# Masked multi-head attention followed by a routed expert feed-forward layer

A Trainium2 kernel in raw Bass, and a series of changes to it. Each change is traced through the code, then its result is given.

For each of 16 batches the kernel projects `x`, splits the masked projection into three bf16 parts, and stacks those parts so that one matmul sums six partial products per score. A first score pass on the tensor engine gives row maxima through the vector engine; a second pass adds mask and maximum rows, and the scalar engine applies the exponential before the value product, the output projection and the routing logits. Rows of hidden state, gate and `x` go to `rows_dram`, and the vector engine, with matmuls on the tensor engine, sorts 2048 tokens into 23 expert tiles. GPSIMD then gathers each tile into a ring of `got` buffers, the tensor, scalar and vector engines run the expert on it, and GPSIMD scatters `y_sb` to the output. All five instruction streams are ordered by counting semaphores, with one semaphore per ring slot for transfers.

## The inputs

The reference program's inputs, by name, type and shape:

~~~text
x: float32 [16, 128, 256]
cond_2048: float32 [16, 256]
L0_cond_Wq: float32 [128, 128]
L0_cond_Wo: float32 [128, 128]
L0_ffn_router_w: float32 [8, 256]
L0_ffn_gate_w: float32 [8, 176, 256]
L0_ffn_up_w: float32 [8, 176, 256]
L0_ffn_down_w: float32 [8, 256, 176]
~~~

## The kernel

This version passes the check below.

~~~python
from contextlib import ExitStack
import numpy as np
import concourse.bass as bass
from concourse import mybir
F32 = mybir.dt.float32
BF16 = mybir.dt.bfloat16
I32 = mybir.dt.int32
U32 = mybir.dt.uint32
ALU = mybir.AluOpType
ACT = mybir.ActivationFunctionType
AX = mybir.AxisListType
P = 128
NEG = -1e30
NH = 8
DK = P // NH
SRING = 8
LEFT = (0, 1, 2, 0, 0, 1)
RIGHT = (0, 1, 0, 1, 2, 0)
ROWS = 6 * DK
ROW_MASK = ROWS
ROW_MAX = ROW_MASK + 1
ROWS2 = ROW_MAX + 2
NSTACK = 5
NPARTS = 4
NV = 3
NX = 6
NCOND = 4
def adaln_ffn(nc, x, cond, wqT, wvT, woT, routerT, guT, dnT, out):
    B, D, T = x.shape
    E = routerT.shape[1]
    I2 = guT.shape[2]
    I = I2 // 2
    IR = I - P
    NT = T // P
    VC = 2 * DK
    HG = P // VC
    NG = NH // HG
    TOK = B * D
    NS = TOK // P + E - 1
    HL = T + E
    LG = P
    GATE = HL
    XROW = HL + 1
    ROW = XROW + T
    CX = P + E
    HOT = 11
    assert D == P and NT == 2 and B == 16
    ctx = ExitStack()
    with ctx:
        def sb(name, shape, dt=F32):
            return ctx.enter_context(nc.sbuf_tensor(name, shape, dt))
        def sem(name):
            return ctx.enter_context(nc.semaphore(name))
        def sems(name, n):
            return [sem(f"{name}{i}") for i in range(n)]
        bank = [ctx.enter_context(nc.psum_tensor(f"bank{i}", [P, 512], F32)) for i in range(8)]
        Q, VM, POST, PV = 5, 6, 7, 4
        rows_dram = nc.dram_tensor("rows_dram", [TOK, ROW], F32, kind="Internal").ap()
        ident = sb("ident", [P, P])
        ident_b = sb("ident_b", [P, P], BF16)
        turn_rt = sb("turn_rt", [P, NT, CX])
        before = sb("before", [P, P], BF16)
        ones_b = sb("ones_b", [P, P], BF16)
        iota_col = sb("iota_col", [P, P], BF16)
        iota_e = sb("iota_e", [P, E], U32)
        iota_p = sb("iota_p", [P, B, NS], BF16)
        iota_b = sb("iota_b", [P, B, NS], BF16)
        iota_s = sb("iota_s", [P, B, NS], BF16)
        fill = sb("fill", [P, E, B])
        tile_e = sb("tile_e", [1, NS, E])
        wq_sb = sb("wq_sb", [P, P])
        wv_sb = sb("wv_sb", [P, P])
        wo_sb = sb("wo_sb", [P, P])
        gu_sb = sb("gu_sb", [P, NT, E, I2])
        dn_sb = sb("dn_sb", [P, E, T])
        dn2_sb = sb("dn2_sb", [IR, E, T])
        cond_sb = sb("cond_sb", [B, T])
        mask2 = sb("mask2", [B, 2, NH, T], BF16)
        cond_all = sb("cond_all", [P, NCOND, T])
        x_sb = sb("x_sb", [P, NX, T])
        q_sb = sb("q_sb", [P, 2, T])
        qm = sb("qm", [P, 2, T])
        rest = sb("rest", [P, 2, T])
        parts = sb("parts", [P, NPARTS, 3, T], BF16)
        stack = [sb(f"stack{r}", [P, 2, NH, T], BF16) for r in range(NSTACK)]
        v_sb = sb("v_sb", [P, NV, NT, NH, VC])
        row_max = sb("row_max", [P, 2, NT, NH])
        max_parts = sb("max_parts", [P, 2, NT, 2, NH], BF16)
        max_rows = sb("max_rows", [2 * NH, 2, T], BF16)
        probs = sb("probs", [P, NH, NT, T])
        pv_sb = sb("pv_sb", [P, NG, T])
        rsum = sb("rsum", [P, NT * NH])
        ctx_sb = sb("ctx_sb", [P, NT, P])
        cx_sb = sb("cx_sb", [P, HL])
        h_sb = sb("h_sb", [P, 3, XROW])
        top = sb("top", [P, 2, E])
        best = sb("best", [P, 2, E], U32)
        gap = sb("gap", [P, B])
        gap_e = sb("gap_e", [P, B])
        gap_1 = sb("gap_1", [P, B])
        onehot = sb("onehot", [P, B, E], BF16)
        earlier = sb("earlier", [P, B + 1, E], BF16)
        filled = sb("filled", [P, E, B])
        tiles = sb("tiles", [P, E])
        tiles_to = sb("tiles_to", [P, E])
        one_e = sb("one_e", [P, E])
        start = sb("start", [P, E])
        start_of = sb("start_of", [P, B, E])
        first_tile = sb("first_tile", [P, B])
        rank_of = sb("rank_of", [P, B, E])
        rank = sb("rank", [P, B])
        rank_i = sb("rank_i", [P, B], I32)
        hi_i = sb("hi_i", [P, B], I32)
        lo_i = sb("lo_i", [P, B], I32)
        rank_hi = sb("rank_hi", [P, B])
        hi = sb("hi", [P, B])
        lo = sb("lo", [P, B])
        lo_hot = sb("lo_hot", [P, B, P], BF16)
        hi_hot = sb("hi_hot", [P, B, NS], BF16)
        cols = sb("cols", [P, B, 2, NS], BF16)
        table = sb("table", [P, NS])
        token = sb("token", [P, NS])
        empty = sb("empty", [P, NS])
        take_i = sb("take_i", [P, NS], I32)
        put_i = sb("put_i", [P, NS], I32)
        expert_cmp = sb("expert_cmp", [1, NS, E])
        expert_f = sb("expert_f", [1, NS])
        expert_i = sb("expert_i", [1, NS], I32)
        got = [sb(f"got{r}", [P, ROW]) for r in range(SRING)]
        gotT = sb("gotT", [P, 2, NT, P])
        silu = sb("silu", [P, 2, I])
        act_sb = sb("act_sb", [P, 2, I])
        actT = sb("actT", [P, 2, NT, P])
        y_sb = [sb(f"y_sb{r}", [P, T]) for r in range(SRING)]
        consts_made = sem("consts_made")
        iotas_made = sem("iotas_made")
        rows_made = sem("rows_made")
        values_made = sem("values_made")
        turn_made = sem("turn_made")
        cond_in = sem("cond_in")
        cond_all_in = sems("cond_all_in", NCOND)
        x_in = sems("x_in", NX)
        wq_in = sem("wq_in")
        wv_in = sem("wv_in")
        wo_in = sem("wo_in")
        router_in = sem("router_in")
        experts_in = sem("experts_in")
        mask_made = sem("mask_made")
        x_out = sem("x_out")
        q_done = sem("q_done")
        q_copied = sem("q_copied")
        qm_made = sem("qm_made")
        part0_made = sem("part0_made")
        rest_made = sem("rest_made")
        parts_made = sem("parts_made")
        first_masked = sem("first_masked")
        first_hi = sem("first_hi")
        first_rest = sem("first_rest")
        first_parts = sem("first_parts")
        stack_in = sems("stack_in", NSTACK)
        mask_in = sems("mask_in", NSTACK)
        v_done = sem("v_done")
        v_copied = sem("v_copied")
        s1_done = sem("s1_done")
        max_done = sem("max_done")
        max_hi_made = sem("max_hi_made")
        max_lo_made = sem("max_lo_made")
        max_turned = sem("max_turned")
        max_copied = sem("max_copied")
        max_in = sems("max_in", 2)
        s2_done = sem("s2_done")
        exp_done = sem("exp_done")
        pv_done = sem("pv_done")
        pv_copied = sem("pv_copied")
        pvT_done = sem("pvT_done")
        recip_done = sem("recip_done")
        norm_done = sem("norm_done")
        cx_done = sem("cx_done")
        cx_copied = sem("cx_copied")
        h_done = sem("h_done")
        h_copied = sem("h_copied")
        h_out = sems("h_out", 3)
        top_made = sem("top_made")
        gap_made = sem("gap_made")
        best_made = sem("best_made")
        onehot_made = sem("onehot_made")
        gap_exp = sem("gap_exp")
        gap_added = sem("gap_added")
        gate_made = sem("gate_made")
        added = sem("added")
        route_step = sem("route_step")
        ranks_done = sem("ranks_done")
        cols_made = sem("cols_made")
        lo_made = sem("lo_made")
        lo_hot_made = sem("lo_hot_made")
        rest_hot_made = sem("rest_hot_made")
        table_done = sem("table_done")
        take_made = sem("take_made")
        put_made = sem("put_made")
        experts_found = sem("experts_found")
        got_in = sems("got_in", SRING)
        g_turned = sem("g_turned")
        g_copied = sem("g_copied")
        gu_done = sem("gu_done")
        silu_done = sem("silu_done")
        act_done = sem("act_done")
        a_turned = sem("a_turned")
        a_copied = sem("a_copied")
        dn_done = sem("dn_done")
        y_done = sem("y_done")
        y_out = sems("y_out", SRING)
        N_EXPERT_DMAS = 14
        STEPS = B + 4
        def there(b):
            return 0 <= b < B
        block = ctx.enter_context(nc.Block())
        @block.gpsimd
        def _(pool):
            g = nc.gpsimd
            g.memset(ident[:, :], 0.0).then_inc(consts_made, 1)
            pool.wait_ge(consts_made, 1)
            g.affine_select(out=ident[:, :], in_=ident[:, :], compare_op=ALU.not_equal, fill=1.0, base=0,
                            pattern=[[-1, P]], channel_multiplier=1).then_inc(consts_made, 1)
            g.memset(v_sb[:, :, :, :, :], 0.0).then_inc(values_made, 1)
            pool.wait_ge(values_made, 1)
            g.memset(v_sb[:, :, :, :, DK:DK + 1], 1.0).then_inc(values_made, 1)
            pool.wait_ge(consts_made, 2)
            g.tensor_copy(ident_b[:, :], ident[:, :]).then_inc(consts_made, 1)
            g.tensor_copy(turn_rt[:, 0, 0:P], ident[:, :]).then_inc(turn_made, 1)
            g.tensor_copy(turn_rt[:, 1, E:CX], ident[:, :]).then_inc(turn_made, 1)
            def make_parts(b):
                k, r = b % 2, b % NPARTS
                pool.wait_ge(q_copied, b)
                pool.wait_ge(cond_all_in[b % NCOND], 16 * (b // NCOND + 1))
                if b == 2:
                    pool.wait_ge(first_parts, 2)
                g.tensor_tensor(qm[:, k, :], q_sb[:, k, :], cond_all[:, b % NCOND, :], ALU.mult).then_inc(qm_made, 1)
                pool.wait_ge(qm_made, b)
                if b >= NPARTS:
                    old = b - NPARTS
                    pool.wait_ge(stack_in[old % NSTACK], 16 * 12 * (old // NSTACK + 1))
                g.tensor_copy(parts[:, r, 0, :], qm[:, k, :]).then_inc(part0_made, 1)
                pool.wait_ge(part0_made, b)
                g.tensor_tensor(rest[:, k, :], qm[:, k, :], parts[:, r, 0, :], ALU.subtract).then_inc(rest_made, 1)
                g.tensor_tensor(parts[:, r, 1, :], qm[:, k, :], parts[:, r, 0, :], ALU.subtract).then_inc(parts_made, 1)
                pool.wait_ge(rest_made, b)
                pool.wait_ge(parts_made, 2 * b - 1)
                g.tensor_tensor(parts[:, r, 2, :], rest[:, k, :], parts[:, r, 1, :], ALU.subtract).then_inc(parts_made, 1)
            def split_max(b):
                k = b % 2
                pool.wait_ge(max_done, NH * (b + 1))
                if b >= 2:
                    pool.wait_ge(max_turned, b - 1)
                g.tensor_copy(max_parts[:, k, :, 0, :], row_max[:, k, :, :]).then_inc(max_hi_made, 1)
                pool.wait_ge(max_hi_made, b + 1)
                g.tensor_tensor(max_parts[:, k, :, 1, :], row_max[:, k, :, :], max_parts[:, k, :, 0, :],
                                ALU.subtract).then_inc(max_lo_made, 1)
            def add_tokens(b):
                pool.wait_ge(onehot_made, b + 1)
                if b > 0:
                    pool.wait_ge(added, b)
                g.tensor_tensor(earlier[:, b + 1, :], earlier[:, b, :], onehot[:, b, :], ALU.add).then_inc(added, 1)
            def add_gap(b):
                pool.wait_ge(gap_exp, b + 1)
                g.tensor_scalar(gap_1[:, b:b + 1], gap_e[:, b:b + 1], 1.0, None, ALU.add).then_inc(gap_added, 1)
            def iota(ap, pattern, base=0, per_partition=0):
                g.iota(ap, pattern, base=base, channel_multiplier=per_partition,
                       allow_small_or_imprecise_dtypes=True).then_inc(iotas_made, 1)
            make_parts(1)
            make_parts(2)
            g.memset(one_e[:, :], 1.0).then_inc(iotas_made, 1)
            g.memset(earlier[:, 0, :], 0.0).then_inc(iotas_made, 1)
            iota(iota_e[:, :], [[1, E]])
            for s in range(STEPS):
                if there(s - 1):
                    split_max(s - 1)
                if there(s + 3):
                    make_parts(s + 3)
                if there(s - 4):
                    add_tokens(s - 4)
                    add_gap(s - 4)
                if s == 1:
                    g.memset(before[:, :], 1.0).then_inc(consts_made, 1)
                    g.memset(ones_b[:, :], 1.0).then_inc(consts_made, 1)
                    pool.wait_ge(consts_made, 5)
                    g.affine_select(out=before[:, :], in_=before[:, :], compare_op=ALU.is_gt, fill=0.0, base=0,
                                    pattern=[[1, P]], channel_multiplier=-1).then_inc(consts_made, 1)
                    iota(iota_col[:, :], [[1, P]])
                if s == 2:
                    iota(iota_p[:, :, :], [[0, B], [0, NS]], 0, 1)
                if s == 3:
                    iota(iota_b[:, :, :], [[1, B], [0, NS]], 1)
                if s == 4:
                    iota(iota_s[:, :, :], [[0, B], [1, NS]])
                if s == 5:
                    iota(fill[:, :, :], [[0, E], [P, B]])
                    iota(tile_e[:, :, :], [[1, NS], [0, E]])
                    pool.wait_ge(iotas_made, 9)
            pool.wait_ge(lo_made, 1)
            for b in range(HOT, B):
                g.tensor_scalar(lo_hot[:, b, :], iota_col[:, :], lo[:, b:b + 1], None, ALU.is_equal).then_inc(rest_hot_made, 1)
            for k in range(3):
                pool.wait_ge(h_out[k], 16 * len(range(k, B, 3)))
            pool.wait_ge(x_out, 16 * B)
            pool.wait_ge(take_made, 1)
            out_rows = out.rearrange("b d t -> (b d) t")
            for n in range(NS + SRING):
                c, m = n % SRING, n - SRING
                if m >= 0:
                    pool.wait_ge(y_done, m + 1)
                    if m == 0:
                        pool.wait_ge(put_made, 1)
                    g.indirect_dma_start(out_rows, bass.IndirectOffsetOnAxis(ap=put_i[:, m:m + 1], axis=0),
                                         y_sb[c][:, :], None, bounds_check=TOK - 1,
                                         oob_is_err=False).then_inc(y_out[c], 16)
                if n < NS:
                    g.indirect_dma_start(got[c][:, :], None, rows_dram[:, :],
                                         bass.IndirectOffsetOnAxis(ap=take_i[:, n:n + 1], axis=0)).then_inc(got_in[c], 16)
            for c in range(SRING):
                pool.wait_ge(y_out[c], 16 * len(range(c, NS, SRING)))
        def load_x(eng, b):
            if b >= NX:
                eng.wait_ge(v_done, b - NX + 1)
            eng.dma_start(x_sb[:, b % NX, :], x[b]).then_inc(x_in[b % NX], 16)
        def load_cond(eng, b):
            if b == NCOND:
                eng.wait_ge(first_masked, 1)
            elif b > NCOND:
                eng.wait_ge(qm_made, b - NCOND)
            eng.dma_start(cond_all[:, b % NCOND, :], cond[b:b + 1, :].to_broadcast([P, T])).then_inc(cond_all_in[b % NCOND], 16)
        def stack_part(eng, b, side, slot):
            part = (LEFT, RIGHT)[side][slot]
            eng.dma_start(stack[b % NSTACK][slot * DK:(slot + 1) * DK, side, :, :],
                          parts[:, b % NPARTS, part, :]).then_inc(stack_in[b % NSTACK], 16)
        def need_parts(eng, b):
            if b == 0:
                eng.wait_ge(first_parts, 2)
            else:
                eng.wait_ge(parts_made, 2 * b)
            if b >= NSTACK:
                eng.wait_ge(s2_done, NH * (b - NSTACK + 1))
        def stack_first(eng, side):
            eng.wait_ge(first_hi, 1)
            for slot in range(6):
                if (LEFT, RIGHT)[side][slot] == 0:
                    stack_part(eng, 0, side, slot)
            for part in (1, 2):
                eng.wait_ge(first_parts, part)
                for slot in range(6):
                    if (LEFT, RIGHT)[side][slot] == part:
                        stack_part(eng, 0, side, slot)
        @block.sync
        def _(sp):
            def read_mask(b):
                k = b % NSTACK
                if b == 0:
                    sp.wait_ge(mask_made, 2)
                if b < NSTACK:
                    sp.wait_ge(rows_made, b + 1)
                sp.dma_start(stack[k][ROW_MASK:ROW_MASK + 1, :, :, :], mask2[b:b + 1, :, :, :]).then_inc(mask_in[k], 16)
            def stack_parts(b):
                need_parts(sp, b)
                for slot in range(6):
                    stack_part(sp, b, 0, slot)
                for slot in range(2):
                    stack_part(sp, b, 1, slot)
            def write_row(b):
                sp.wait_ge(gate_made, b + 1)
                sp.dma_start(rows_dram[b * P:(b + 1) * P, 0:XROW], h_sb[:, b % 3, :]).then_inc(h_out[b % 3], 16)
            def write_x(b):
                sp.dma_start(rows_dram[b * P:(b + 1) * P, XROW:ROW], x[b]).then_inc(x_out, 16)
            def load_experts(i):
                if i < 8:
                    k, e = i // 4, i % 4 * 2
                    sp.dma_start(gu_sb[:, k, e:e + 2, :],
                                 guT[e:e + 2, k * P:(k + 1) * P, :].rearrange("e p i -> p e i")).then_inc(experts_in, 16)
                elif i < 12:
                    e = (i - 8) * 2
                    sp.dma_start(dn_sb[:, e:e + 2, :], dnT[e:e + 2, 0:P, :].rearrange("e i t -> i e t")).then_inc(experts_in, 16)
                else:
                    e = (i - 12) * 4
                    sp.dma_start(dn2_sb[:, e:e + 4, :], dnT[e:e + 4, P:I, :].rearrange("e i t -> i e t")).then_inc(experts_in, 16)
            for b in range(4):
                load_x(sp, b)
            stack_first(sp, 0)
            stack_parts(1)
            read_mask(0)
            read_mask(1)
            sp.dma_start(wo_sb[:, :], woT).then_inc(wo_in, 16)
            sp.dma_start(turn_rt[:, 0, P:CX], routerT[0:P, :]).then_inc(router_in, 16)
            sp.dma_start(turn_rt[:, 1, 0:E], routerT[P:2 * P, :]).then_inc(router_in, 16)
            for s in range(STEPS):
                if there(s + 2):
                    stack_parts(s + 2)
                    read_mask(s + 2)
                if there(s + 4):
                    load_x(sp, s + 4)
                    load_cond(sp, s + 4)
                if there(s - 5):
                    write_row(s - 5)
                if there(s - 2):
                    write_x(s - 2)
                if 0 <= s - 2 < N_EXPERT_DMAS:
                    load_experts(s - 2)
            write_row(B - 1)
        @block.tensor
        def _(pe):
            t_ = nc.tensor
            def project_q(b):
                pe.wait_ge(x_in[b % NX], 16 * (b // NX + 1))
                if b == 0:
                    pe.wait_ge(wq_in, 16)
                elif b == 1:
                    pe.wait_ge(first_masked, 1)
                else:
                    pe.wait_ge(q_copied, b - 1)
                t_.matmul(bank[Q][:, 0:T], wq_sb[:, :], x_sb[:, b % NX, :], start=True, stop=True).then_inc(q_done, 1)
            def project_v(b):
                if b == 0:
                    pe.wait_ge(wv_in, 16)
                else:
                    pe.wait_ge(max_copied, b)
                for k in range(NT):
                    mm = t_.matmul(bank[VM][:, T + k * P:T + (k + 1) * P], x_sb[:, b % NX, k * P:(k + 1) * P], wv_sb[:, :],
                                   start=True, stop=True)
                mm.then_inc(v_done, 1)
            def turn_max(b):
                pe.wait_ge(max_lo_made, b + 1)
                pe.wait_ge(v_copied, b + 1)
                if b == 0:
                    pe.wait_ge(consts_made, 3)
                to = bank[VM][:, :].bitcast(BF16)
                for q in range(NT):
                    mm = t_.transpose(to[0:2 * NH, q * P:(q + 1) * P],
                                      max_parts[:, b % 2, q, :, :].rearrange("p a h -> p (a h)"), ident_b[:, :])
                mm.then_inc(max_turned, 1)
            def scores_for_max(b, h):
                k, n = b % NSTACK, NH * b + h
                if h == 0:
                    pe.wait_ge(stack_in[k], 16 * 12 * (b // NSTACK + 1))
                if n >= 2:
                    pe.wait_ge(max_done, n - 1)
                for q in range(NT):
                    mm = t_.matmul(bank[h % 2][:, q * T:(q + 1) * T], stack[k][0:ROWS, 0, h, q * P:(q + 1) * P],
                                   stack[k][0:ROWS, 1, h, :], start=True, stop=True)
                mm.then_inc(s1_done, 1)
            def scores_for_exp(b, h):
                k, n = b % NSTACK, NH * b + h
                if h == 0:
                    pe.wait_ge(max_in[b % 2], 16 * (b // 2 + 1))
                    pe.wait_ge(mask_in[k], 16 * (b // NSTACK + 1))
                if n >= 2:
                    pe.wait_ge(exp_done, n - 1)
                for q in range(NT):
                    mm = t_.matmul(bank[2 + h % 2][:, q * T:(q + 1) * T], stack[k][0:ROWS2, 0, h, q * P:(q + 1) * P],
                                   stack[k][0:ROWS2, 1, h, :], start=True, stop=True)
                mm.then_inc(s2_done, 1)
            def apply_probs(b, g, k):
                if k == 0:
                    pe.wait_ge(exp_done, NH * b + HG * (g + 1))
                    if g == 0:
                        pe.wait_ge(v_copied, b + 1)
                        if b > 0:
                            pe.wait_ge(pv_copied, b)
                for c in range(HG):
                    mm = t_.matmul(bank[PV][c * VC:(c + 1) * VC, g * T:(g + 1) * T], v_sb[:, b % NV, k, HG * g + c, :],
                                   probs[:, HG * g + c, k, :], start=(k == 0), stop=(k == NT - 1))
                if k == NT - 1:
                    mm.then_inc(pv_done, 1)
            def turn_products(b):
                pe.wait_ge(pv_copied, b + 1)
                if b > 0:
                    pe.wait_ge(h_copied, b)
                for q in range(NT):
                    for g in range(NG):
                        mm = t_.transpose(bank[POST][:, (q * NG + g) * P:(q * NG + g + 1) * P],
                                          pv_sb[:, g, q * P:(q + 1) * P], ident[:, :])
                mm.then_inc(pvT_done, 1)
            def turn_context(b):
                pe.wait_ge(norm_done, b + 1)
                if b == 0:
                    pe.wait_ge(router_in, 32)
                    pe.wait_ge(turn_made, 2)
                for k in range(NT):
                    mm = t_.matmul(bank[POST][:, k * P:k * P + CX], ctx_sb[:, k, :], turn_rt[:, k, :],
                                   start=(k == 0), stop=(k == NT - 1), skip_group_check=True)
                mm.then_inc(cx_done, 1)
            def project_out(b):
                pe.wait_ge(cx_copied, b + 1)
                if b == 0:
                    pe.wait_ge(wo_in, 16)
                t_.matmul(bank[POST][:, 0:HL], wo_sb[:, :], cx_sb[:, :], start=True, stop=True).then_inc(h_done, 1)
            project_q(0)
            project_q(1)
            project_q(2)
            for s in range(STEPS):
                for h in range(NH):
                    if there(s):
                        scores_for_max(s, h)
                    if there(s - 2):
                        scores_for_exp(s - 2, h)
                    if h in (0, 1) and there(s - 3):
                        apply_probs(s - 3, 1, h)
                    if h == 2:
                        if there(s - 1):
                            turn_max(s - 1)
                        if there(s + 3):
                            project_q(s + 3)
                    if h == 3 and there(s - 3):
                        turn_products(s - 3)
                    if h == 4 and there(s):
                        project_v(s)
                    if h in (5, 6) and there(s - 2):
                        apply_probs(s - 2, 0, h - 5)
                    if h == 5 and there(s - 3):
                        turn_context(s - 3)
                    if h == 7 and there(s - 3):
                        project_out(s - 3)
            pe.wait_ge(added, B)
            pe.wait_ge(consts_made, 6)
            t_.matmul(bank[0][:, 0:B * E], before[:, :], onehot[:, :, :].rearrange("p b e -> p (b e)"), start=True, stop=False)
            t_.matmul(bank[0][:, 0:B * E], ones_b[:, :], earlier[:, 0:B, :].rearrange("p b e -> p (b e)"), start=False, stop=True)
            t_.matmul(bank[1][:, 0:E], ones_b[:, :], earlier[:, B, :], start=True, stop=True).then_inc(ranks_done, 1)
            pe.wait_ge(cols_made, 1)
            order = list(range(HOT, B)) + list(range(HOT))
            pe.wait_ge(rest_hot_made, B - HOT)
            for b in order:
                if b < HOT:
                    pe.wait_ge(lo_hot_made, b + 1)
                mm = t_.matmul(bank[2][:, 0:2 * NS], lo_hot[:, b, :], cols[:, b, :, :].rearrange("p a s -> p (a s)"),
                               start=(b == order[0]), stop=(b == order[-1]))
            mm.then_inc(table_done, 1)
            pe.wait_ge(experts_found, 1)
            pe.wait_ge(experts_in, 16 * N_EXPERT_DMAS)
            def expert_of(n):
                return pe.value_load(expert_i[0:1, n:n + 1], min_val=0, max_val=E - 1)
            def turn_got(n):
                c = n % SRING
                pe.wait_ge(got_in[c], 16 * (n // SRING + 1))
                if n > 0:
                    pe.wait_ge(g_copied, n)
                for k in range(NT):
                    at = k * (P + E)
                    mm = t_.transpose(bank[0][:, k * P:(k + 1) * P], got[c][:, at:at + P], ident[:, :])
                mm.then_inc(g_turned, 1)
            def gate_up(n, e):
                m2 = n % 2
                pe.wait_ge(g_copied, n + 1)
                if n >= 2:
                    pe.wait_ge(act_done, n - 1)
                for k in range(NT):
                    mm = t_.matmul(bank[1 + m2][:, 0:I2], gotT[:, m2, k, :],
                                   gu_sb[:, k, bass.ds(e, 1), :].rearrange("p a i -> p (a i)"),
                                   start=(k == 0), stop=(k == NT - 1))
                mm.then_inc(gu_done, 1)
            def turn_act(n):
                m2 = n % 2
                pe.wait_ge(act_done, n + 1)
                if n > 0:
                    pe.wait_ge(a_copied, n)
                t_.transpose(bank[3][:, 0:P], act_sb[:, m2, 0:P], ident[:, :])
                t_.transpose(bank[3][0:IR, P:2 * P], act_sb[:, m2, P:I], ident[:, :]).then_inc(a_turned, 1)
            def down(n, e):
                m2 = n % 2
                pe.wait_ge(a_copied, n + 1)
                if n >= 2:
                    pe.wait_ge(y_done, n - 1)
                t_.matmul(bank[4 + m2][:, 0:T], actT[:, m2, 0, :],
                          dn_sb[:, bass.ds(e, 1), :].rearrange("p a t -> p (a t)"), start=True, stop=False)
                t_.matmul(bank[4 + m2][:, 0:T], actT[0:IR, m2, 1, :],
                          dn2_sb[:, bass.ds(e, 1), :].rearrange("p a t -> p (a t)"),
                          start=False, stop=True).then_inc(dn_done, 1)
            experts = [expert_of(n) for n in range(NS)]
            for n in range(NS + 3):
                if n < NS:
                    turn_got(n)
                if n >= 1 and n - 1 < NS:
                    gate_up(n - 1, experts[n - 1])
                if n >= 2 and n - 2 < NS:
                    turn_act(n - 2)
                if n >= 3:
                    down(n - 3, experts[n - 3])
        @block.scalar
        def _(act):
            a = nc.scalar
            def copy_q(b):
                act.wait_ge(q_done, b + 1)
                if b >= 3:
                    act.wait_ge(qm_made, b - 2)
                a.copy(q_sb[:, b % 2, :], bank[Q][:, 0:T]).then_inc(q_copied, 1)
            def copy_v(b):
                act.wait_ge(v_done, b + 1)
                if b == 0:
                    act.wait_ge(values_made, 2)
                if b >= NV:
                    act.wait_ge(pv_done, NG * (b - NV + 1))
                a.copy(v_sb[:, b % NV, :, :, 0:DK],
                       bank[VM][:, T:2 * T].rearrange("p (k h c) -> p k h c", k=NT, h=NH)).then_inc(v_copied, 1)
            def exponential(b, h):
                act.wait_ge(s2_done, NH * b + h + 1)
                if h % HG == 0 and b > 0:
                    act.wait_ge(pv_done, NG * (b - 1) + h // HG + 1)
                a.activation(probs[:, h, :, :].rearrange("p k t -> p (k t)"), bank[2 + h % 2][:, 0:NT * T], ACT.Exp,
                             scale=float(DK) ** -0.5).then_inc(exp_done, 1)
            def copy_products(b):
                act.wait_ge(pv_done, NG * (b + 1))
                if b > 0:
                    act.wait_ge(pvT_done, b)
                a.copy(pv_sb[:, :, :].rearrange("p g t -> p (g t)"), bank[PV][:, :]).then_inc(pv_copied, 1)
            def copy_context(b):
                act.wait_ge(cx_done, b + 1)
                if b > 0:
                    act.wait_ge(h_done, b)
                a.copy(cx_sb[:, :], bank[POST][:, 0:HL]).then_inc(cx_copied, 1)
            def copy_hidden(b):
                act.wait_ge(h_done, b + 1)
                if b >= 3:
                    act.wait_ge(h_out[b % 3], 16 * (b // 3))
                a.copy(h_sb[:, b % 3, 0:HL], bank[POST][:, 0:HL]).then_inc(h_copied, 1)
            def exp_gap(b):
                act.wait_ge(gap_made, b + 1)
                a.activation(gap_e[:, b:b + 1], gap[:, b:b + 1], ACT.Exp).then_inc(gap_exp, 1)
            def write_max(b):
                k = b % 2
                act.wait_ge(max_copied, b + 1)
                act.dma_start(stack[b % NSTACK][ROW_MAX:ROW_MAX + 2, 1, :, :], max_rows[:, k, :]).then_inc(max_in[k], 16)
            act.dma_start(wq_sb[:, :], wqT).then_inc(wq_in, 16)
            load_cond(act, 0)
            load_cond(act, 1)
            load_cond(act, 2)
            act.dma_start(wv_sb[:, :], wvT).then_inc(wv_in, 16)
            load_cond(act, 3)
            act.dma_start(cond_sb[:, :], cond).then_inc(cond_in, 16)
            copy_q(1)
            stack_first(act, 1)
            copy_q(2)
            need_parts(act, 1)
            for slot in range(2, 6):
                stack_part(act, 1, 1, slot)
            for s in range(STEPS):
                for h in range(NH):
                    if there(s - 2):
                        exponential(s - 2, h)
                    if h % 2 == 0 and there(s + 2):
                        if h == 0:
                            need_parts(act, s + 2)
                        stack_part(act, s + 2, 1, 2 + h // 2)
                    if h == 0 and there(s - 4):
                        copy_hidden(s - 4)
                    if h == 1 and there(s - 3):
                        copy_products(s - 3)
                    if h == 2 and there(s + 3):
                        copy_q(s + 3)
                    if h == 3 and there(s - 1):
                        write_max(s - 1)
                    if h == 4 and there(s - 4):
                        exp_gap(s - 4)
                    if h == 5 and there(s):
                        copy_v(s)
                    if h == 6 and there(s - 3):
                        copy_context(s - 3)
            act.wait_ge(gap_exp, B)
            a.activation(silu[:, 0, 0:B], gap[:, :], ACT.Silu)
            for n in range(NS + 3):
                if n < NS:
                    act.wait_ge(g_turned, n + 1)
                    if n >= 2:
                        act.wait_ge(gu_done, n - 1)
                    a.copy(gotT[:, n % 2, :, :].rearrange("p k s -> p (k s)"), bank[0][:, 0:2 * P]).then_inc(g_copied, 1)
                m = n - 1
                if 0 <= m < NS:
                    act.wait_ge(gu_done, m + 1)
                    if m >= 2:
                        act.wait_ge(act_done, m - 1)
                    a.activation(silu[:, m % 2, :], bank[1 + m % 2][:, 0:I], ACT.Silu).then_inc(silu_done, 1)
                m = n - 2
                if 0 <= m < NS:
                    act.wait_ge(a_turned, m + 1)
                    if m >= 2:
                        act.wait_ge(dn_done, m - 1)
                    a.copy(actT[:, m % 2, 0, :], bank[3][:, 0:P])
                    a.copy(actT[0:IR, m % 2, 1, :], bank[3][0:IR, P:2 * P]).then_inc(a_copied, 1)
        @block.vector
        def _(dve):
            v = nc.vector
            minus_pair = float(np.frombuffer(np.array([0xBF80BF80], np.uint32).tobytes(), np.float32)[0])
            def minus_rows(k):
                v.memset(stack[k][ROW_MASK:P, 0, :, :].rearrange("p h t -> p (h t)").bitcast(F32), minus_pair).then_inc(rows_made, 1)
            minus_rows(0)
            dve.wait_ge(q_done, 1)
            dve.wait_ge(cond_all_in[0], 16)
            v.tensor_tensor(qm[:, 0, :], bank[Q][:, 0:T], cond_all[:, 0, :], ALU.mult).then_inc(first_masked, 1)
            dve.wait_ge(first_masked, 1)
            v.tensor_copy(parts[:, 0, 0, :], qm[:, 0, :]).then_inc(first_hi, 1)
            dve.wait_ge(first_hi, 1)
            v.tensor_tensor(rest[:, 0, :], qm[:, 0, :], parts[:, 0, 0, :], ALU.subtract).then_inc(first_rest, 1)
            v.tensor_tensor(parts[:, 0, 1, :], qm[:, 0, :], parts[:, 0, 0, :], ALU.subtract).then_inc(first_parts, 1)
            dve.wait_ge(first_rest, 1)
            dve.wait_ge(first_parts, 1)
            v.tensor_tensor(parts[:, 0, 2, :], rest[:, 0, :], parts[:, 0, 1, :], ALU.subtract).then_inc(first_parts, 1)
            for k in range(1, NSTACK):
                minus_rows(k)
            dve.wait_ge(cond_in, 16)
            all_heads = cond_sb[:, :].rearrange("b (o t) -> b o t", o=1).to_broadcast([B, NH, T])
            v.tensor_scalar(mask2[:, 0, :, :], all_heads, -NEG, NEG, ALU.mult, ALU.add).then_inc(mask_made, 1)
            v.tensor_copy(mask2[:, 1, :, :], all_heads).then_inc(mask_made, 1)
            def reduce_max(b, h):
                dve.wait_ge(s1_done, NH * b + h + 1)
                if h == 0 and b >= 2:
                    dve.wait_ge(max_lo_made, b - 1)
                v.tensor_reduce(row_max[:, b % 2, :, h:h + 1],
                                bank[h % 2][:, 0:NT * T].rearrange("p (q k) -> p q k", q=NT), AX.X, ALU.max).then_inc(max_done, 1)
            def copy_max(b):
                dve.wait_ge(max_turned, b + 1)
                if b >= 2:
                    dve.wait_ge(max_in[b % 2], 16 * (b // 2))
                v.tensor_copy(max_rows[:, b % 2, :], bank[VM][:, :].bitcast(BF16)[0:2 * NH, 0:T]).then_inc(max_copied, 1)
            def normalize(b):
                dve.wait_ge(pvT_done, b + 1)
                if b > 0:
                    dve.wait_ge(cx_done, b)
                pv = bank[POST][:, :].rearrange("p (g c) -> p g c", c=VC)
                v.reciprocal(rsum[:, :], pv[:, :, DK]).then_inc(recip_done, 1)
                dve.wait_ge(recip_done, b + 1)
                v.tensor_tensor(ctx_sb[:, :, :].rearrange("p k (h c) -> p (k h) c", h=NH), pv[:, :, 0:DK],
                                rsum[:, :].rearrange("p (g o) -> p g o", o=1).to_broadcast([P, NT * NH, DK]),
                                ALU.mult).then_inc(norm_done, 1)
            def logits_of(b):
                return h_sb[:, b % 3, LG:LG + E]
            def find_top(b):
                dve.wait_ge(h_copied, b + 1)
                v.max(out=top[:, b % 2, :], in_=logits_of(b)).then_inc(top_made, 1)
            def find_best(b):
                dve.wait_ge(top_made, b + 1)
                v.tensor_tensor(gap[:, b:b + 1], top[:, b % 2, 1:2], top[:, b % 2, 0:1], ALU.subtract).then_inc(gap_made, 1)
                v.max_index(out=best[:, b % 2, :], in_max=top[:, b % 2, :], in_values=logits_of(b)).then_inc(best_made, 1)
            def mark_best(b):
                dve.wait_ge(best_made, b + 1)
                if b == 0:
                    dve.wait_ge(iotas_made, 3)
                v.tensor_tensor(onehot[:, b, :], iota_e[:, :], best[:, b % 2, 0:1].to_broadcast([P, E]),
                                ALU.is_equal).then_inc(onehot_made, 1)
            def make_gate(b):
                dve.wait_ge(gap_added, b + 1)
                v.reciprocal(h_sb[:, b % 3, GATE:GATE + 1], gap_1[:, b:b + 1]).then_inc(gate_made, 1)
            for s in range(STEPS):
                for h in range(NH):
                    if there(s):
                        reduce_max(s, h)
                    if h == 1 and there(s - 4):
                        find_top(s - 4)
                    if h == 2 and there(s - 1):
                        copy_max(s - 1)
                    if h == 3 and there(s - 4):
                        find_best(s - 4)
                        mark_best(s - 4)
                    if h == 4 and there(s - 3):
                        normalize(s - 3)
                    if h == 6 and there(s - 4):
                        make_gate(s - 4)
            marked = [0]
            def mark(ins):
                marked[0] += 1
                ins.then_inc(route_step, 1)
                return marked[0]
            def need(step):
                dve.wait_ge(route_step, step)
            def per_token(ap, n):
                return ap.rearrange("p (b o) -> p b o", o=1).to_broadcast([P, B, n])
            dve.wait_ge(iotas_made, 9)
            dve.wait_ge(ranks_done, 1)
            is_filled = mark(v.tensor_tensor(filled[:, :, :], bank[1][:, 0:E].rearrange("p (e o) -> p e o", o=1).to_broadcast([P, E, B]),
                                             fill[:, :, :], ALU.is_gt))
            is_rank_of = mark(v.tensor_tensor(rank_of[:, :, :], bank[0][:, 0:B * E].rearrange("p (b e) -> p b e", b=B),
                                              onehot[:, :, :], ALU.mult))
            need(is_filled)
            is_tiles = mark(v.tensor_reduce(tiles[:, :], filled[:, :, :], AX.X, ALU.add))
            need(is_rank_of)
            is_rank = mark(v.tensor_reduce(rank[:, :], rank_of[:, :, :], AX.X, ALU.add))
            need(is_tiles)
            is_tiles_to = mark(v.tensor_tensor_scan(tiles_to[:, :], one_e[:, :], tiles[:, :], 0.0, ALU.mult, ALU.add))
            need(is_rank)
            is_rank_i = mark(v.tensor_copy(rank_i[:, :], rank[:, :]))
            need(is_tiles_to)
            is_start = mark(v.tensor_tensor(start[:, :], tiles_to[:, :], tiles[:, :], ALU.subtract))
            need(is_rank_i)
            is_lo_i = mark(v.tensor_scalar(lo_i[:, :], rank_i[:, :], P - 1, None, ALU.bitwise_and))
            is_hi_i = mark(v.tensor_scalar(hi_i[:, :], rank_i[:, :], 7, None, ALU.logical_shift_right))
            need(is_start)
            is_start_of = mark(v.tensor_tensor(start_of[:, :, :], start[:, :].rearrange("p (o e) -> p o e", o=1).to_broadcast([P, B, E]),
                                               onehot[:, :, :], ALU.mult))
            need(is_lo_i)
            v.tensor_copy(lo[:, :], lo_i[:, :]).then_inc(lo_made, 1)
            need(is_hi_i)
            mark(v.tensor_copy(rank_hi[:, :], hi_i[:, :]))
            need(is_start_of)
            is_first = mark(v.tensor_reduce(first_tile[:, :], start_of[:, :, :], AX.X, ALU.add))
            need(is_first)
            is_hi = mark(v.tensor_tensor(hi[:, :], first_tile[:, :], rank_hi[:, :], ALU.add))
            need(is_hi)
            is_hot = mark(v.tensor_tensor(hi_hot[:, :, :], iota_s[:, :, :], per_token(hi[:, :], NS), ALU.is_equal))
            dve.wait_ge(lo_made, 1)
            for b in range(HOT):
                v.tensor_scalar(lo_hot[:, b, :], iota_col[:, :], lo[:, b:b + 1], None, ALU.is_equal).then_inc(lo_hot_made, 1)
                if b == 0:
                    need(is_hot)
                    v.tensor_tensor(cols[:, :, 0, :], hi_hot[:, :, :], iota_b[:, :, :], ALU.mult)
                    v.tensor_tensor(cols[:, :, 1, :], hi_hot[:, :, :], iota_p[:, :, :], ALU.mult).then_inc(cols_made, 1)
            to_b = tiles_to[0:1, :].rearrange("p (o e) -> p o e", o=1).to_broadcast([1, NS, E])
            is_cmp = mark(v.tensor_tensor(expert_cmp[:, :, :], tile_e[:, :, :], to_b, ALU.is_ge))
            need(is_cmp)
            is_expert = mark(v.tensor_reduce(expert_f[:, :], expert_cmp[:, :, :], AX.X, ALU.add))
            need(is_expert)
            v.tensor_scalar(expert_i[:, :], expert_f[:, :], float(E - 1), None, ALU.min).then_inc(experts_found, 1)
            dve.wait_ge(table_done, 1)
            need(mark(v.tensor_scalar(table[:, :], bank[2][:, 0:NS], float(P), -float(P), ALU.mult, ALU.add)))
            need(mark(v.tensor_tensor(token[:, :], table[:, :], bank[2][:, NS:2 * NS], ALU.add)))
            v.tensor_scalar(take_i[:, :], token[:, :], 0.0, None, ALU.max).then_inc(take_made, 1)
            need(mark(v.tensor_scalar(empty[:, :], token[:, :], 0.0, float(2 * TOK), ALU.is_lt, ALU.mult)))
            v.tensor_tensor(put_i[:, :], token[:, :], empty[:, :], ALU.add).then_inc(put_made, 1)
            for n in range(NS + 3):
                m = n - 1
                if 0 <= m < NS:
                    dve.wait_ge(silu_done, m + 1)
                    if m >= 2:
                        dve.wait_ge(a_turned, m - 1)
                    dve.wait_ge(got_in[m % SRING], 16 * (m // SRING + 1))
                    v.scalar_tensor_tensor(out=act_sb[:, m % 2, :], in0=silu[:, m % 2, :], scalar=got[m % SRING][:, GATE:GATE + 1],
                                           in1=bank[1 + m % 2][:, I:I2], op0=ALU.mult, op1=ALU.mult).then_inc(act_done, 1)
                m = n - 3
                if 0 <= m < NS:
                    c = m % SRING
                    dve.wait_ge(dn_done, m + 1)
                    if m >= SRING:
                        dve.wait_ge(y_out[c], 16 * (m // SRING))
                    v.tensor_tensor(y_sb[c][:, :], bank[4 + m % 2][:, 0:T], got[c][:, XROW:ROW], ALU.add).then_inc(y_done, 1)
def kernel(x, cond_2048, L0_cond_Wq, L0_cond_Wo, L0_ffn_router_w, L0_ffn_gate_w, L0_ffn_up_w, L0_ffn_down_w):
    import numpy as np
    import concourse.bacc as bacc
    from concourse import mybir as mb
    from concourse.bass_utils import run_bass_kernel_spmd as run
    dk = L0_cond_Wq.shape[0] // NH
    wqT = np.asarray(L0_cond_Wq).reshape(NH, dk, -1).transpose(2, 1, 0).reshape(-1, NH * dk)
    data = {
        "x": x, "cond": cond_2048, "wqT": wqT, "wvT": np.asarray(L0_cond_Wq).T, "woT": L0_cond_Wo.T, "routerT": L0_ffn_router_w.T,
        "guT": np.concatenate([L0_ffn_gate_w.transpose(0, 2, 1), L0_ffn_up_w.transpose(0, 2, 1)], axis=2),
        "dnT": L0_ffn_down_w.transpose(0, 2, 1),
    }
    nc = bacc.Bacc("TRN2", target_bir_lowering=False, num_devices=1)
    arrays, args = {}, []
    for name, a in data.items():
        a = np.ascontiguousarray(a)
        arrays[f"in_{name}"] = a
        args.append(nc.dram_tensor(f"in_{name}", a.shape, mb.dt.from_np(a.dtype), kind="ExternalInput").ap())
    args.append(nc.dram_tensor("out_0", x.shape, mb.dt.from_np(x.dtype), kind="ExternalOutput").ap())
    adaln_ffn(nc, *args)
    r = run(nc, [arrays], core_ids=[0])
    return r.results[0]["out_0"]
~~~

## The check

Each version is built for the chip and then run in the instruction-level simulator with its race detector on. The run must end, and the outputs must be finite and agree with the reference within bounds. A version can fail by a data race (a PSUM bank conflict among them), a semaphore race, a deadlock, NaN or inf, wrong values, a read of memory that it has not written, or a refusal by the build. The simulator fills memory that was never written with NaN and refuses most reads of bytes that still belong to an earlier tile.

## Change 1, to the kernel above

~~~diff
--- before.py
+++ after.py
@@ -330,7 +330,7 @@
             eng.dma_start(cond_all[:, b % NCOND, :], cond[b:b + 1, :].to_broadcast([P, T])).then_inc(cond_all_in[b % NCOND], 16)
         def stack_part(eng, b, side, slot):
             part = (LEFT, RIGHT)[side][slot]
-            eng.dma_start(stack[b % NSTACK][slot * DK:(slot + 1) * DK, side, :, :],
+            eng.dma_start(stack[b % NSTACK][slot:ROWS:6, side, :, :],
                           parts[:, b % NPARTS, part, :]).then_inc(stack_in[b % NSTACK], 16)
         def need_parts(eng, b):
             if b == 0:
@@ -384,18 +384,19 @@
                 load_x(sp, b)
             stack_first(sp, 0)
             stack_parts(1)
-            read_mask(0)
-            read_mask(1)
             sp.dma_start(wo_sb[:, :], woT).then_inc(wo_in, 16)
             sp.dma_start(turn_rt[:, 0, P:CX], routerT[0:P, :]).then_inc(router_in, 16)
             sp.dma_start(turn_rt[:, 1, 0:E], routerT[P:2 * P, :]).then_inc(router_in, 16)
             for s in range(STEPS):
-                if there(s + 2):
-                    stack_parts(s + 2)
-                    read_mask(s + 2)
                 if there(s + 4):
                     load_x(sp, s + 4)
                     load_cond(sp, s + 4)
+                if there(s + 2):
+                    stack_parts(s + 2)
+                    if s == 0:
+                        read_mask(0)
+                        read_mask(1)
+                    read_mask(s + 2)
                 if there(s - 5):
                     write_row(s - 5)
                 if there(s - 2):
@@ -576,6 +577,8 @@
                     turn_got(n)
                 if n >= 1 and n - 1 < NS:
                     gate_up(n - 1, experts[n - 1])
+                if n + 1 < NS:
+                    experts.append(expert_of(n + 1))
                 if n >= 2 and n - 2 < NS:
                     turn_act(n - 2)
                 if n >= 3:
~~~

The change stripes `stack_part` rows through `stack` with step 6, moves the `sync` queue's loads ahead of `stack_parts` and its first mask reads after it, and appends further `expert_of` loads to `experts`. Two things are to be checked: whether both sides of `stack` keep each `parts` row paired over exactly `0:ROWS`, and whether the tensor engine's registers can hold all the values `expert_of` loads.

`stack_part` serves both sides, so `slot:ROWS:6` applies to left and right alike. `ROWS` is 96 and `slot` runs from 0 to 5, so each slice names 16 rows, `slot + 6*i`, and the six slices cover 0 to 95 once. Row `slot + 6*i` holds coordinate `i` of part `LEFT[slot]` on one side and of `RIGHT[slot]` on the other, so the contraction sums the same 96 products. The step lies in dim 0, where the Trainium skill (DMA: Bandwidth & Descriptors) says the partition is taken from.

`experts` starts with 23 values, and the loop indexes at most 22. The 22 appended values land at 23 to 44, which no line reads, so none must be held past its load.

On `sync`, masks 0 and 1 are still read once each, after `stack_parts(2)`, which waits for `parts_made` at 4 and for nothing from `scores_for_exp`. From `s` = 2 the advanced `load_x(s + 4)` needs `project_v(s - 2)`, issued, from `s` = 3, one tensor step before the `scores_for_exp(s - 3)` that `stack_parts(s + 2)` awaits; at `s` = 2 it is `project_v(0)`, in tensor step 0, which reads batch 0's stack alone. The advanced `load_cond(s + 4)` needs `qm_made` at `s`, or `first_masked` when `s` is 0, and the `parts_made` count that `stack_parts(s + 2)` awaits is reached after either.

Verdict: it passes the check.

Result: the version passed the check.

## Change 2, on top of change 1

~~~diff
--- before.py
+++ after.py
@@ -571,18 +571,19 @@
                 t_.matmul(bank[4 + m2][:, 0:T], actT[0:IR, m2, 1, :],
                           dn2_sb[:, bass.ds(e, 1), :].rearrange("p a t -> p (a t)"),
                           start=False, stop=True).then_inc(dn_done, 1)
-            experts = [expert_of(n) for n in range(NS)]
             for n in range(NS + 3):
+                if n >= 1 and n - 1 < NS:
+                    e_up = expert_of(n - 1)
+                if n >= 3:
+                    e_down = expert_of(n - 3)
                 if n < NS:
                     turn_got(n)
                 if n >= 1 and n - 1 < NS:
-                    gate_up(n - 1, experts[n - 1])
-                if n + 1 < NS:
-                    experts.append(expert_of(n + 1))
+                    gate_up(n - 1, e_up)
                 if n >= 2 and n - 2 < NS:
                     turn_act(n - 2)
                 if n >= 3:
-                    down(n - 3, experts[n - 3])
+                    down(n - 3, e_down)
         @block.scalar
         def _(act):
             a = nc.scalar
~~~

The change drops the `experts` list and calls `expert_of` inside the tile loop, once for `gate_up` and once again for `down`. Two things are to be checked: whether `e_up` and `e_down` carry the expert of the tile that `gate_up` and `down` process in that iteration, and whether the registers that the repeated `expert_of` calls take fit what the tensor engine has.

`e_up = expert_of(n - 1)` stands under the same condition as `gate_up(n - 1, e_up)`, for `n` from 1 to 23. `e_down = expert_of(n - 3)` stands under the same condition as `down(n - 3, e_down)`, for `n` from 3 to 25. With `NS` at 23, each reads entries 0 to 22 of `expert_i` once, and the entry is the tile's own number.

`expert_i` has one writer, the vector engine's `ALU.min` instruction that raises `experts_found`. The tensor engine passes `pe.wait_ge(experts_found, 1)` before the loop, and no later line writes the buffer. The second read of an entry therefore returns the same expert as the first.

The loop makes 46 loads, but the last use of `e_up` is in that iteration's `gate_up`, and the last use of `e_down` is in that iteration's `down`. Two values are live together, where the version it starts from carries a list of 23 into the loop. The build by `bacc.Bacc` allocates the registers and has fewer to hold. The loads add no wait and no increment, so the tile pipeline keeps its order.

Verdict: it passes the check.

Result: the version passed the check.

## Change 3, on top of change 1

~~~diff
--- before.py
+++ after.py
@@ -571,7 +571,7 @@
                 t_.matmul(bank[4 + m2][:, 0:T], actT[0:IR, m2, 1, :],
                           dn2_sb[:, bass.ds(e, 1), :].rearrange("p a t -> p (a t)"),
                           start=False, stop=True).then_inc(dn_done, 1)
-            experts = [expert_of(n) for n in range(NS)]
+            experts = [expert_of(0)]
             for n in range(NS + 3):
                 if n < NS:
                     turn_got(n)
~~~

The change loads only the first tile's expert before the tile loop and leaves the remaining loads to the `experts.append` call inside it. Two things are to be checked: whether `experts[n - 1]` and `experts[n - 3]` exist and name the right tile when `gate_up` and `down` use them, and whether the values live at once fit the tensor engine's registers.

`experts` now begins with entry 0, and iteration `n` appends entry `n + 1` after `gate_up`. When `gate_up(n - 1, experts[n - 1])` is reached, iterations 0 to `n - 1` have appended entries up to `n` (22 at most), so index `n - 1` exists and came from `expert_of(n - 1)`. `down` uses `experts[n - 3]`, which is older still. The guard `n + 1 < NS` stops after `n` = 21 with entry 22, and the last uses are `experts[22]` in `gate_up` at `n` = 23 and in `down` at `n` = 25.

Every load reads `expert_i` behind `pe.wait_ge(experts_found, 1)`, and the buffer is written once, by the instruction that raises that semaphore. A load made inside the loop sees the same final values.

Just after the append in iteration `n`, entries `n - 3` to `n` still await `down`, and `n + 1` is new. That is five live values. The version it starts from loads 23 before the loop, all still to be used when it begins, so the register demand on the tensor engine falls.

Verdict: it passes the check.

Result: the version passed the check.
